# A change to a kernel

A Trainium2 kernel in Tile. Each change is traced through the code before it is run; then its result is given, and at the end why.

## The inputs

From the reference program:

~~~python
kernel_name = 'mk_gps_d4_gnn_r16_1f8160'
~~~

The reference program's inputs, by name, type and shape:

~~~text
x: float32 [3125, 256]
src: int32 [50000]
dst: int32 [50000]
edge_weight: float32 [50000]
L0_gnn_W: float32 [256, 256]
L0_gnn_att_src: float32 [4, 64]
L0_gnn_att_dst: float32 [4, 64]
L0_gnn_bias: float32 [256]
L0_gnn_gamma: float32 [256]
L0_gnn_beta: float32 [256]
L0_mix_w_qkv: float32 [256, 768]
L0_mix_b_qkv: float32 [768]
L0_mix_kln_g: float32 [32]
L0_mix_kln_b: float32 [32]
L0_mix_vln_g: float32 [32]
L0_mix_vln_b: float32 [32]
L0_mix_w1: float32 [256, 256]
L0_mix_b1: float32 [256]
L0_mix_w2: float32 [256, 256]
L0_mix_b2: float32 [256]
L0_ffn_gate_w: float32 [256, 8]
L0_ffn_gate_b: float32 [8]
L0_ffn_W1: float32 [8, 256, 512]
L0_ffn_b1: float32 [8, 512]
L0_ffn_W2: float32 [8, 512, 256]
L0_ffn_b2: float32 [8, 256]
L1_gnn_c1_w1: float32 [256, 256]
L1_gnn_c1_b1: float32 [256]
L1_gnn_c1_w2: float32 [256, 256]
L1_gnn_c1_b2: float32 [256]
L1_gnn_c1_g: float32 [256]
L1_gnn_c1_b: float32 [256]
L1_gnn_bn1_g: float32 [256]
L1_gnn_bn1_b: float32 [256]
L1_gnn_c2_w1: float32 [256, 256]
L1_gnn_c2_b1: float32 [256]
L1_gnn_c2_w2: float32 [256, 256]
L1_gnn_c2_b2: float32 [256]
L1_gnn_c2_g: float32 [256]
L1_gnn_c2_b: float32 [256]
L1_gnn_bn2_g: float32 [256]
L1_gnn_bn2_b: float32 [256]
L1_mix_W_qkv: float32 [256, 384]
L1_mix_W_out: float32 [128, 256]
L1_mix_b_out: float32 [256]
L1_ffn_Wg: float32 [256, 8]
L1_ffn_bg: float32 [8]
L1_ffn_bias: float32 [8]
L1_ffn_W1: float32 [8, 256, 512]
L1_ffn_b1: float32 [8, 512]
L1_ffn_W2: float32 [8, 512, 256]
L1_ffn_b2: float32 [8, 256]
L2_gnn_W: float32 [256, 256]
L2_gnn_att_src: float32 [8, 32]
L2_gnn_att_dst: float32 [8, 32]
L2_gnn_bias: float32 [256]
L2_gnn_gamma: float32 [256]
L2_gnn_beta: float32 [256]
L2_mix_W_qkv: float32 [256, 768]
L2_mix_b_qkv: float32 [768]
L2_mix_W_out: float32 [256, 256]
L2_mix_b_out: float32 [256]
L2_ffn_attention_mask: float32 [8, 1, 1, 256]
L2_ffn_wr: float32 [256, 1]
L2_ffn_br: float32 [1]
L2_ffn_w1: float32 [256, 1024]
L2_ffn_b1: float32 [1024]
L2_ffn_w2: float32 [1024, 256]
L2_ffn_b2: float32 [256]
L3_gnn_W1: float32 [256, 512]
L3_gnn_b1: float32 [512]
L3_gnn_W2: float32 [512, 512]
L3_gnn_b2: float32 [512]
L3_gnn_W3: float32 [512, 256]
L3_gnn_b3: float32 [256]
L3_mix_wq: float32 [256, 256]
L3_mix_wk: float32 [256, 256]
L3_mix_wv: float32 [256, 256]
L3_mix_wo: float32 [256, 256]
L3_mix_bo: float32 [256]
L3_mix_ln_k_g: float32 [64]
L3_mix_ln_k_b: float32 [64]
L3_mix_ln_v_g: float32 [64]
L3_mix_ln_v_b: float32 [64]
L3_ffn_Wr: float32 [256, 8]
L3_ffn_br: float32 [8]
L3_ffn_ln_g: float32 [8, 256]
L3_ffn_ln_b: float32 [8, 256]
L3_ffn_W1: float32 [8, 256, 1024]
L3_ffn_b1: float32 [8, 1024]
L3_ffn_W2: float32 [8, 1024, 256]
L3_ffn_b2: float32 [8, 256]
~~~

## The kernel

This version passes the check below. Parts that the changes do not touch are left out, as marked.

~~~python
import math
from contextlib import ExitStack
import concourse.bass as bass
import concourse.tile as tile
from concourse import bass_isa, mybir
from concourse._compat import with_exitstack
from concourse.masks import make_identity
F32 = mybir.dt.float32
BF16 = mybir.dt.bfloat16
I32 = mybir.dt.int32
AF = mybir.ActivationFunctionType
ALU = mybir.AluOpType
AX = mybir.AxisListType
ET = mybir.EngineType
PSUM = bass.MemoryType.PSUM
DRAM = bass.MemoryType.DRAM
P = 128
N = 3125
D = 256
NB = 25
NP = NB * P
LAST = N - (NB - 1) * P
BB = 5
E = 50000
EP, EC = 125, 400
NC = 391
NS = 416
G = 4
NE = 8
# ... lines 30 to 32 left out
LOW = -1e30
QS = NS // 4
# ... lines 35 to 38 left out
def bc(ap, shape):
    idx, full = [], []
    own = list(ap.shape)
    for n in shape:
        if n is None:
            idx.append(slice(None))
            full.append(own.pop(0))
        else:
            idx.append(None)
            full.append(n)
    assert not own
    return ap[tuple(idx)].to_broadcast(full)
class Net:
    def __init__(self, ctx, tc, a, out):
# ... lines 53 to 55 left out
        self.dram = ctx.enter_context(tc.tile_pool(name="dram", bufs=1, space=DRAM))
        self.ident = c.tile([P, P], F32, name="ident")
# ... lines 58 to 61 left out
        self.row = c.tile([P, 1], F32, name="row")
        nc.gpsimd.iota(self.row, pattern=[[0, 1]], base=0, channel_multiplier=1,
                       allow_small_or_imprecise_dtypes=True)
        self.before = c.tile([P, P], F32, name="before")
        nc.vector.tensor_scalar(self.before, self.cols, self.row, None, op0=ALU.is_lt)
        self.earlier = c.tile([P, P], F32, name="earlier")
        nc.vector.tensor_scalar(self.earlier, self.cols, self.row, None, op0=ALU.is_gt)
        self.real = c.tile([P, 1], F32, name="real")
        nc.vector.tensor_scalar(self.real, self.row, float(LAST), None, op0=ALU.is_lt)
# ... lines 71 to 77 left out
        self.ones = c.tile([P, P], F32, name="ones")
        nc.vector.memset(self.ones, 1.0)
        self.ones3 = c.tile([3, P], BF16, name="ones3")
# ... lines 81 to 85 left out
        with tc.tile_pool(name="zeros", bufs=1) as zp:
# ... lines 87 to 99 left out
    def plain(self, pool, name):
        w = self.a[name]
        t = pool.tile(list(w.shape), F32, name=name)
        self.nc.sync.dma_start(t, w)
        return t
    def rows(self, pool, name):
# ... lines 106 to 108 left out
        self.nc.sync.dma_start(t, bass.AP(tensor=w.tensor, offset=w.offset, ap=[[0, P], [1, n]]))
        return t
    def edges(self):
        nc, tc, c = self.nc, self.tc, self.ec
        self.src = c.tile([P, NS], I32, name="src")
        self.dl = c.tile([P, NS], F32, name="dl")
        self.ew = c.tile([P, NS], F32, name="ew")
        self.blk = c.tile([1, NS], I32, name="blk")
        self.dl_rows, self.lo_rows, self.hi_rows, self.lo2_rows, self.hi2_rows = (
            self.dram.tile([NS, P], BF16, name=n) for n in ("dl_rows", "lo_rows", "hi_rows", "lo2_rows", "hi2_rows"))
# ... lines 119 to 123 left out
        with tc.tile_pool(name="edge", bufs=1) as p:
# ... lines 125 to 152 left out
            with tc.tile_pool(name="bad_ps", bufs=1, space=PSUM) as ps:
# ... lines 154 to 158 left out
            with tc.If(unsorted > 0):
                half = self.dram.tile([E, 4], F32, name="half")
                self.sort_by(rec, P, "low", half)
                with tc.tile_pool(name="again", bufs=1) as ap:
# ... lines 163 to 165 left out
        with tc.tile_pool(name="slot", bufs=1) as p, tc.tile_pool(name="slot_ps", bufs=1, space=PSUM) as ps:
# ... lines 167 to 169 left out
            at = 4 * (P - 1) + 1
# ... lines 171 to 217 left out
            rows = p.tile([n, 3, 4, P], F32, name="rows")
# ... lines 219 to 238 left out
                q = ps.tile([P, NS], F32, name="tr", bufs=2)
# ... lines 240 to 247 left out
    def runs(self, dl, b):
        nc, tc, n = self.nc, self.tc, QS
        with tc.tile_pool(name="run", bufs=1) as p, tc.tile_pool(name="run_ps", bufs=1, space=PSUM) as ps:
            reset, pen, later = (self.marks[:, i] for i in range(3))
            before = p.tile([n, 4, P], F32, name="before")
            nc.vector.tensor_scalar(before, dl, 0.0, None, op0=ALU.is_lt)
            after = p.tile([n, 4, P], F32, name="after")
# ... lines 255 to 278 left out
            table = self.dram.tile([NS, P], F32, name="nodes")
# ... lines 280 to 306 left out
            at = p.tile([P, NB, P], F32, name="at")
# ... lines 308 to 321 left out
    def sort_by(self, rec, nk, what, to):
        nc, tc = self.nc, self.tc
        with tc.tile_pool(name="so", bufs=1) as p, tc.tile_pool(name="so2", bufs=2) as p2, \
                tc.tile_pool(name="so_ps", bufs=1, space=PSUM) as ps:
# ... lines 326 to 334 left out
            for b in range(nk):
                oh = p2.tile([EP, EC], F32, name="oh")
                nc.vector.tensor_scalar(oh, key, float(b), None, op0=ALU.is_equal, op1=ALU.add,
                                        accum_out=cnt[:, b:b + 1])
            after = p.tile([P, P], F32, name="after")
# ... lines 340 to 352 left out
            at = p.tile([EP, EC], F32, name="at")
            nc.vector.memset(at, 0.0)
            for b in range(nk):
                oh = p2.tile([EP, EC], F32, name="oh")
# ... lines 357 to 370 left out
    def stats(self, pool, x, nb, name, eps=EPS):
        nc = self.nc
        mv = pool.tile([P, nb, 2], F32, name=name + "mv")
        for i in range(nb):
# ... lines 375 to 377 left out
        rs = pool.tile([P, nb], F32, name=name + "rs")
        nc.scalar.activation(rs, mv[:, :, 1], AF.Sqrt, bias=self.eps, scale=1.0)
        nc.vector.reciprocal(rs, rs)
        return mv, rs
    def normed(self, out, x, mv, rs, i):
        self.nc.vector.tensor_scalar(out, x, mv[:, i, 0:1], rs[:, i:i + 1], op0=ALU.subtract, op1=ALU.mult)
    def to_T(self, ps, rows, out):
        nc = self.nc
        q = ps.tile([P, 2, P], F32, name="mm")
        for k in range(2):
            nc.tensor.transpose(q[:, k, :], rows[:, k * P:(k + 1) * P], self.ident)
        nc.any.tensor_copy(out, q)
# ... lines 390 to 399 stand in the diff
        for i, (l, r) in enumerate(mm):
            nc.tensor.matmul(q, l, r, start=(i == 0), stop=(i == len(mm) - 1))
    def norm_x(self, keep_xn=False, each=None, parts=False, turn=True):
        nc, tc = self.nc, self.tc
        with tc.tile_pool(name="ln", bufs=2) as p, tc.tile_pool(name="ln_ps", bufs=3, space=PSUM) as ps:
            for b in range(0, NB, BB):
                mv, rs = self.stats(p, lambda i: self.x[:, b + i, :], BB, "ln")
                xn = p.tile([P, BB, D], F32, name="xn")
                xT, at = self.xT, b
                if parts:
                    xT, at = p.tile([P, 2, BB * P], F32, name="xg"), 0
                for i in range(BB):
                    self.normed(xn[:, i, :], self.x[:, b + i, :], mv, rs, i)
                    if turn:
                        self.to_T(ps, xn[:, i, :], xT[:, :, (at + i) * P:(at + i + 1) * P])
                if keep_xn:
                    nc.vector.tensor_add(self.x[:, b:b + BB, :], self.x[:, b:b + BB, :], xn)
                if each is not None:
                    each(p, ps, b, xn, *([xT] if parts else []))
    def block_of(self, t, *engines):
        return self.nc.values_load(self.blk[0:1, t:t + 1], engines=engines, min_val=0, max_val=NB - 1,
                                   skip_runtime_bounds_check_because=IN_RANGE)
    def gather(self, out, table, t):
        self.nc.gpsimd.indirect_dma_start(
            out=out, out_offset=None, in_=table,
            in_offset=bass.IndirectOffsetOnAxis(ap=self.src[:, t:t + 1], axis=0))
    def one_hot(self, pool, g):
        oh = pool.tile([P, G, P], F32, name="oh")
        self.nc.vector.tensor_tensor(oh, bc(self.dl[:, g * G:(g + 1) * G], [None, None, P]),
                                     bc(self.cols, [None, G, None]), ALU.is_equal)
        return oh
    def add_to(self, agg, t, q, w):
        at = agg.rearrange("p t w -> p (t w)")[:, bass.ds(self.block_of(t, ET.DVE) * w, w)]
        self.nc.vector.tensor_tensor(at, at, q, ALU.add)
    def add_group(self, agg, g, q):
        for j in range(G):
            self.add_to(agg, g * G + j, q[j], agg.shape[2])
# ... lines 437 to 448 stand in the diff
                                            op0=ALU.is_equal, op1=ALU.mult)
            else:
                oh = self.one_hot(pool, g)
            if g:
                self.add_group(agg, g - 1, sums.pop(g - 1))
            sums[g] = self.sum_group(ps, oh, msg, w)
            if steps is not None:
                next(steps, None)
        self.add_group(agg, g, sums.pop(g))
    def sum_group(self, ps, oh, msg, w):
        n = 512 // w or 1
        out = []
        for j in range(G):
# ... lines 462 to 468 stand in the diff
        nc, tc = self.nc, self.tc
        kk = 2 if H > 4 else 1
        nh = (NB + kk - 1) // kk
        M = nh * H
# ... lines 473 to 478 stand in the diff
            rest = p.tile([P, kk, nh, H], F32, name="rest")
            if kk * nh > NB:
                nc.vector.memset(rest, 0.0)
            for k in range(kk):
                n = (NB - k + kk - 1) // kk
                nc.vector.tensor_copy(rest[:, k, :n, :], al[:, k::kk, :])
            rf = rest.rearrange("p k n h -> p k (n h)")
            for i in range(3):
# ... lines 487 to 492 stand in the diff
            mine = p.tile([P, 1], F32, name="mine")
            nc.vector.tensor_copy(mine, own)
            head = p.tile([P, 1], F32, name="head")
            nc.vector.scalar_tensor_tensor(head, mine, -float(H), self.row, op0=ALU.mult, op1=ALU.add)
# ... lines 497 to 499 left out
            for k in range(kk):
                nc.vector.tensor_scalar(which[:, k:k + 1], self.row, float(k * P), None, op0=ALU.add)
            wides = {}
            def wide(rows, g, n, name):
                if g % LG == 0:
                    t = p2.tile([P, LG * G * P], BF16, name=name, bufs=3)
                    r = rows[g * G:(g + LG) * G]
                    nc.sync.dma_start(t[:n], bass.AP(tensor=r.tensor, offset=r.offset, ap=[[0, n], [1, LG * G * P]]))
                    wides[name] = t
                return wides[name][:, (g % LG) * G * P:(g % LG + 1) * G * P]
            def look_up(g):
                lw, hw = wide(lo, g, P, "lw"), wide(hi, g, M, "hw")
                oh = p2.tile([P, kk, G * P], BF16, name="ohl")
                for k in range(kk):
                    nc.vector.tensor_scalar(oh[:, k, :], lw, which[:, k:k + 1], None, op0=ALU.is_equal)
                q = ps.tile([P, G * P], F32, name="q1")
                mm = [(k, i) for k in range(kk) for i in range(3)]
                for k, i in mm:
                    nc.tensor.matmul(q[:M], t3[:, k, i, :], oh[:, k, :], start=((k, i) == mm[0]),
                                     stop=((k, i) == mm[-1]))
                return hw, q
            def select(g, hw, q):
                pr = p2.tile([P, G * P], F32, name="pr")
                nc.vector.scalar_tensor_tensor(pr[:M], hw[:M], mine[:M], q[:M], op0=ALU.is_equal, op1=ALU.mult)
                q3 = ps.tile([H, G * P], F32, name="q3")
                nc.tensor.matmul(q3, pick[:M], pr[:M], start=True, stop=True)
# ... lines 526 to 545 stand in the diff
                nc.tensor.transpose(q, v[:, :, P - 1], self.ident[:QS, :QS])
# ... lines 547 to 562 stand in the diff
            nc.vector.tensor_tensor(over[:, 1:], ends[:, :NS - 1], self.links[:H, 1, 1:], ALU.add)
            q = ps.tile([QS, 4, H], F32, name="ov", bufs=1)
            for i in range(4):
                nc.tensor.transpose(q[:, i, :], over[:, i * QS:(i + 1) * QS], self.ident[:H, :H])
            ov = p.tile([QS, 4, H], F32, name="ovs")
            nc.vector.tensor_copy(ov, q)
            for i in range(4):
                r = p.tile([QS, P, H], F32, name="r", bufs=8 // H)
# ... lines 571 to 573 left out
                nc.sync.dma_start(segm[i * QS * P:(i + 1) * QS * P].rearrange("(t e) h -> t (e h)", e=P),
                                  r.rearrange("t e h -> t (e h)"))
    def gat(self, pool, pre, H, tiny, side, deg=None):
        nc, tc = self.nc, self.tc
        C = D // H
        W = D + H + (deg is not None)
# ... lines 580 to 583 left out
        bias, gamma = self.rows(pool, pre + "bias"), self.rows(pool, pre + "gamma")
# ... lines 585 to 592 left out
        al = pool.tile([P, 2, NB, H], F32, name="al")
        ase = pool.tile([P, NS, H], F32, name="ase")
        with tc.tile_pool(name="gat_ps", bufs=3, space=PSUM) as ps:
# ... lines 596 to 614 left out
        left = pool.tile([P, NB, 2, H], F32, name="left")
# ... lines 616 to 621 left out
        nc.vector.tensor_tensor(ws, al[:, 0], al[:, 1], ALU.add)
        nc.vector.scalar_tensor_tensor(ws, ws, 0.2, ws, op0=ALU.mult, op1=ALU.max)
        nc.vector.tensor_tensor(ws, ws, dm[:, :, 1, :], ALU.subtract)
        dmf = dm3.rearrange("p t s h k -> p (t s h k)")
        Z = 2
        ng = NS // G
        state = {}
        heads = agg[:, :, :D].rearrange("p t (h c) -> p t h c", h=H)
        with ExitStack() as own:
            steps = side(own)
            msgs = own.enter_context(tc.tile_pool(name="msgs", bufs=5))
            ps = own.enter_context(tc.tile_pool(name="gat_ps", bufs=1, space=PSUM))
            pds = [ps.tile([P, Z * G, 2, H, 3], F32, name=f"pd{i}") for i in range(2)]
            def terms(k):
                t0, n = k * Z * G, Z * G
                dr = pool.tile([P, n, P], BF16, name="dr")
                rows = self.dl_rows[t0:t0 + n]
                nc.sync.dma_start(dr, bass.AP(tensor=rows.tensor, offset=rows.offset, ap=[[0, P], [P, n], [1, P]]))
# ... lines 640 to 655 stand in the diff
                nc.vector.tensor_tensor(z, ase[:, t0:t0 + n, :], pd[:, :, 0, :], ALU.add)
                nc.vector.scalar_tensor_tensor(z, z, 0.2, z, op0=ALU.mult, op1=ALU.max)
                nc.vector.tensor_tensor(z, z, pd[:, :, 1, :], ALU.subtract)
                al_ = pool.tile([P, n, H], F32, name="alpha")
                nc.scalar.activation(al_, z, AF.Exp)
                state["w", k] = al_
            def fetch(g):
                msg = msgs.tile([P, G, W], F32, name="msg")
                for j in range(G):
                    self.gather(msg[:, j, :D], htab, g * G + j)
                state["msg", g] = msg
            def scale(g):
                msg = state["msg", g]
                al_ = state["w", g // Z][:, (g % Z) * G:(g % Z + 1) * G, :]
                mh = msg[:, :, :D].rearrange("p j (h c) -> p j h c", h=H)
                nc.vector.tensor_tensor(mh, mh, bc(al_, [None, None, None, C]), ALU.mult)
                nc.scalar.copy(msg[:, :, D:D + H], al_)
                if deg is not None:
                    nc.vector.memset(msg[:, :, D + H:], 1.0)
                state["oh", g] = self.one_hot(pool, g)
            def sums(g):
                oh, msg = state.pop(("oh", g)), state.pop(("msg", g))
# ... lines 678 to 737 left out
    def centre(self, pool, w, c):
        nc = self.nc
        v = w.rearrange("p k (h c) -> p k h c", c=c)
        m = pool.tile(list(v.shape[:3]), F32, name="cm")
        nc.vector.tensor_reduce(m, v, axis=AX.X, op=ALU.add)
        nc.vector.tensor_scalar(m, m, -1.0 / c, None, op0=ALU.mult)
        nc.vector.tensor_tensor(v, v, bc(m, [None, None, None, c]), ALU.add)
# ... lines 745 to 753 left out
    def through(self, pool, ps, wT, bd, w, own=False):
        nc, n = self.nc, wT.shape[1]
        aT = pool.tile([P, n, D], F32, name="aT")
        for j in range(n):
            q = ps.tile([P, 512], F32, name="mm")[:, :D]
            nc.tensor.matmul(q, bd[:, j, :], wT[:, j, :], start=True, stop=True)
            nc.scalar.copy(aT[:, j, :], q)
            if own:
                at = aT[:, j, j * P:(j + 1) * P]
                nc.vector.tensor_tensor(at, at, self.ident, ALU.add)
        m = pool.tile([P, 2, w.shape[2]], F32, name="through")
        for k in range(2):
            q = ps.tile([P, 512], F32, name="mm")[:, :w.shape[2]]
            for j in range(n):
                nc.tensor.matmul(q, aT[:, j, k * P:(k + 1) * P], w[:, j, :], start=(j == 0), stop=(j == n - 1))
            nc.scalar.copy(m[:, k, :], q)
        return m
    def key_values(self, mw, mp, ps, w, bias, gb, hc, bd, nb=BB):
        nc = self.nc
# ... lines 773 to 780 stand in the diff
        tot = ps.tile([1, 512], F32, name="tot", bufs=1)
        yield
        for b in range(0, NB, nb):
            kv = mp.tile([P, nb, 512], F32, name="kv")
            m = mp.tile([P, nb, ng], F32, name="m")
            for i in range(nb):
                q = ps.tile([P, 512], F32, name="mm")
                self.tok(q, self.xT, b + i, w, slice(D, 3 * D), bias=bias)
                nc.scalar.copy(kv[:, i, :], q)
                sq = mp.tile([P, 512], F32, name="sq")
                nc.scalar.activation(sq, q, AF.Square)
                nc.vector.tensor_reduce(m[:, i, :], sq.rearrange("p (h c) -> p h c", c=hc), axis=AX.X, op=ALU.add)
                yield
            nc.scalar.activation(m, m, AF.Sqrt, bias=self.eps, scale=1.0 / hc)
            nc.vector.reciprocal(m, m)
            for i in range(nb):
# ... lines 797 to 805 left out
        gk, bk, gv, bv = gb
# ... lines 807 to 820 left out
        nc.vector.tensor_scalar(nbv, bv, float(N), None, op0=ALU.mult)
        nc.vector.tensor_tensor(s3, s3, bc(nbv, [None, 2 * r, None]), ALU.add)
        nc.vector.tensor_scalar(sv, sv, bk, None, op0=ALU.mult)
        full = mw.tile([P, 2, P], F32, name="full")
        f3 = full.rearrange("p k (h c) -> p (k h) c", c=hc)
        nc.vector.tensor_tensor(f3, acc.rearrange("p k (h c) -> p (k h) c", c=hc), gvb, ALU.mult)
        for k in range(2):
            fk = full[:, k, :].rearrange("p (h c) -> p h c", c=hc)
            nc.vector.scalar_tensor_tensor(fk, bc(bv, [None, r, None]), sk[:, k:k + 1], fk, op0=ALU.mult, op1=ALU.add)
        nc.vector.scalar_tensor_tensor(full, full, gk, sv, op0=ALU.mult, op1=ALU.add)
        nc.vector.memset(bd, 0.0)
        for h in range(0, P, hc):
            nc.vector.tensor_scalar(bd[h:h + hc, :, h:h + hc], full[h:h + hc, :, h:h + hc], 1.0 / N, None, op0=ALU.mult)
        yield
    def mix0(self, mw, own):
        nc, tc = self.nc, self.tc
        mp = own.enter_context(tc.tile_pool(name="mix2", bufs=2))
        mz = own.enter_context(tc.tile_pool(name="mix1", bufs=1))
# ... lines 839 to 845 stand in the diff
        bd = mw.tile([P, 2, P], F32, name="bd")
        def steps():
            self.add_rows(mz, "L0_gnn_beta", "L0_mix_b2")
            wT = self.turned(mz, ps, w, 2, "wT")
            yield from self.key_values(mz, mp, ps, w, bias, gb, 32, bd)
            m = self.through(mz, ps, wT, bd, w1, own=True)
            yield
            q = ps.tile([P, 512], F32, name="mm")
            for j in range(2):
                nc.tensor.matmul(q[:, j:j + 1], bd[:, j, :], bq[:, j:j + 1], start=True, stop=True)
            t = mz.tile([P, 2], F32, name="bqd")
# ... lines 857 to 862 left out
            nc.vector.tensor_tensor(b1, b1, q[:, :2], ALU.add)
# ... lines 864 to 877 left out
    def mix1(self, mw, mp, ps):
        nc = self.nc
        pre = "L1_mix_"
        w, wo = self.weight(mw, pre + "W_qkv"), self.weight(mw, pre + "W_out")
        kT = mw.tile([P, NP], F32, name="kT")
        def steps():
# ... lines 884 to 897 left out
            for t in range(NB):
# ... lines 899 to 901 left out
                kv = mp.tile([P, 2, P], F32, name="kv")
# ... lines 903 to 916 left out
            for t in range(NB):
                q = ps.tile([P, 512], F32, name="mm")[:, :D]
                self.tok(q, self.xT, t, m)
# ... lines 920 to 922 left out
    def mix2(self, mw, own):
        nc, tc = self.nc, self.tc
        mp = own.enter_context(tc.tile_pool(name="mix2", bufs=2))
        mz = own.enter_context(tc.tile_pool(name="mix1", bufs=1))
# ... lines 927 to 942 stand in the diff
            nc.vector.memset(zero, 0.0)
            nc.tensor.matmul(acc.rearrange("p k f -> p (k f)"), self.ones[0:1, :], zero, start=True, stop=False)
            tot = ps.tile([1, D], F32, name="tot", bufs=1)
# ... lines 946 to 952 stand in the diff
                    nc.scalar.activation(qk[:, s, :], q[:, s * D:(s + 1) * D], AF.Square, accum_out=s2[:, s:s + 1])
                nc.vector.tensor_scalar(s2, s2, 1e-7, None, op0=ALU.add)
                nc.vector.reciprocal(s2, s2)
                sq = mp.tile([P, 2, D], F32, name="sq")
                nc.scalar.activation(sq[:, 0, :], qk[:, 0, :], AF.Square, scale=s2[:, 0:1], accum_out=fr[:, t, 1:2])
                nc.scalar.activation(sq[:, 1, :], qk[:, 1, :], AF.Square, scale=s2[:, 1:2])
# ... lines 959 to 965 stand in the diff
                    nc.tensor.matmul(acc[:, k, :], qk[:n, 1, k * P:(k + 1) * P], v[:n],
                                     start=False, stop=(t == NB - 1 and k == 1))
                nc.tensor.matmul(tot, self.ones[:n, 0:1], sq[:n, 1, :], start=(t == 0), stop=(t == NB - 1))
                yield
            ts = mz.tile([1, D], F32, name="ts")
            nc.scalar.copy(ts, tot)
            q = ps.tile([P, 512], F32, name="mm")
            for k in range(2):
                nc.tensor.matmul(q[:, k:k + 1], ts[:, k * P:(k + 1) * P], self.ones[0:1, 0:1], start=True, stop=True)
            nk = mz.tile([P, 2], F32, name="nk")
# ... lines 976 to 978 left out
            kv = mz.tile([P, 2, D], F32, name="kv")
            for k in range(2):
                nc.vector.tensor_scalar(kv[:, k, :], acc[:, k, :], nk[:, k:k + 1], 1.0 / math.sqrt(N),
# ... lines 982 to 987 left out
            kvT = self.turned(mz, ps, kv, 2, "kvT")
            ko = mz.tile([P, 2, D], F32, name="ko")
            for k in range(2):
# ... lines 991 to 993 left out
                nc.scalar.copy(ko[:, k, :], q)
            yield
            wvT = self.turned(mz, ps, w[:, :, 512:], 2, "wvT")
            vo = mz.tile([P, 2, D], F32, name="vo")
            for k in range(2):
                q = ps.tile([P, 512], F32, name="mm")[:, :D]
                for j in range(2):
                    nc.tensor.matmul(q, wvT[:, j, k * P:(k + 1) * P], wo[:, j, :], start=(j == 0), stop=(j == 1))
                nc.scalar.copy(vo[:, k, :], q)
# ... lines 1003 to 1010 stand in the diff
                for k in range(2):
                    q = ps.tile([P, 512], F32, name="mm")[:, :n]
                    self.feat(q, self.xT, s, n, w, k * P)
                    nc.scalar.activation(q2[:, k, :n], q, AF.Square, bias=bq[:, k:k + 1])
                yield
                for i in range(n // P):
# ... lines 1017 to 1023 stand in the diff
                    yield
        return steps()
    def mix3(self, mw, own, ps):
        tc = self.tc
        mp = own.enter_context(tc.tile_pool(name="mix2", bufs=2))
        mz = own.enter_context(tc.tile_pool(name="mix1", bufs=1))
        pre = "L3_mix_"
        w, wo = self.weight(mw, pre + "wqkv"), self.weight(mw, pre + "wo")
        gb = [self.plain(mw, pre + n) for n in ("ln_k_g", "ln_k_b")] + [self.rows(mw, pre + n) for n in ("ln_v_g", "ln_v_b")]
        bd = mw.tile([P, 2, P], F32, name="bd")
        def steps():
            self.add_rows(mz, "L3_gnn_b3", pre + "bo")
            wT = self.turned(mz, ps, w, 2, "wT")
            yield from self.key_values(mz, mp, ps, w, None, gb, 64, bd, nb=1)
            m = self.through(mz, ps, wT, bd, wo)
# ... lines 1039 to 1045 left out
    def split3(self, pool, src, n, name):
        nc = self.nc
        f = n // P
        v = pool.tile([P, f], F32, name="spv")
        nc.sync.dma_start(v, src.rearrange("(p f) -> p f", p=P))
        parts = pool.tile([P, 3, f], BF16, name="sp3")
        for k in range(3):
            nc.vector.tensor_copy(parts[:, k, :], v)
            if k < 2:
                nc.vector.tensor_tensor(v, v, parts[:, k, :], ALU.subtract)
        out = self.dram.tile([3, n], BF16, name=name)
        nc.sync.dma_start(out.rearrange("k (p f) -> p k f", p=P), parts)
        return out
    def mixture(self, pre, names, kind, gate, gate_b, H, act, twice=False, affine=None):
# ... lines 1060 to 1062 left out
        with tc.tile_pool(name="mo", bufs=1) as p:
# ... lines 1064 to 1068 left out
            with tc.tile_pool(name="spl", bufs=2) as sp:
                b1 = self.split3(sp, a[b1n].rearrange("e h -> (e h)"), NE * H, pre + "b1_3")
                b2d = self.split3(sp, a[b2n].rearrange("e h -> (e h)"), NE * D, pre + "b2_3")
            b2 = p.tile([3, NE * D], BF16, name="b2")
# ... lines 1073 to 1083 left out
            with tc.tile_pool(name="ro", bufs=1) as r1, tc.tile_pool(name="ro2", bufs=2) as r:
# ... lines 1085 to 1088 left out
                def route(pool, ps, b, xn, xT):
                    rows = xn
                    if twice:
                        rows = r.tile([P, BB, D], F32, name="x2")
# ... lines 1093 to 1121 left out
                    at = r.tile([P, BB, 2], F32, name="at")
# ... lines 1123 to 1185 left out
            with tc.tile_pool(name="sl3", bufs=3) as s3, tc.tile_pool(name="sl2", bufs=2) as s2, \
                    tc.tile_pool(name="pt", bufs=1, space=PSUM) as pt, \
                    tc.tile_pool(name="ph", bufs=2, space=PSUM) as ph:
                state = {}
                def load(t):
                    at = nc.values_load(rows_at[0:1, t:t + 1], engines=(ET.SP,), min_val=0,
# ... lines 1192 to 1254 left out
            with tc.tile_pool(name="co", bufs=8) as g:
# ... lines 1256 to 1264 left out
    def exps(self, pool, lg):
        nc, nb, n = self.nc, lg.shape[1], lg.shape[2]
# ... lines 1267 to 1272 left out
    def over_sum(self, pool, e, guard=False):
        nc, nb, n = self.nc, e.shape[1], e.shape[2]
# ... lines 1275 to 1282 left out
    def top2(self, pool, once, v):
        nc, nb, n = self.nc, v.shape[1], v.shape[2]
# ... lines 1285 to 1295 left out
    def layer0(self):
        nc, tc = self.nc, self.tc
        self.norm_x(keep_xn=True)
        with tc.tile_pool(name="mix", bufs=1) as mw:
            with tc.tile_pool(name="gnn", bufs=1) as gw, tc.tile_pool(name="gnn2", bufs=2) as gp:
                self.gat(Pools(gw, gp, GAT_ONE), "L0_gnn_", 4, 1e-16, lambda own: self.mix0(mw, own), deg=self.deg)
    def ffn0(self):
        self.mixture("L0_ffn_", ("W1", "b1", "W2", "b2"), "plain", "L0_ffn_gate_w", ["L0_ffn_gate_b"], 512, AF.Gelu)
    def batch_norm(self, pool, h, g, b, name):
# ... lines 1305 to 1312 left out
        nc.scalar.activation(sc, mv[:, :, 1], AF.Sqrt, bias=self.eps, scale=1.0)
# ... lines 1314 to 1318 left out
        return sc, sh
    def conv1(self, pool, ps, i, src, hT, steps):
# ... lines 1321 to 1327 stand in the diff
        nc.vector.memset(agg, 0.0)
        for b in range(0, NB, BB):
            hb = pool.tile([P, BB, D], F32, name="hb")
            for k in range(BB):
                q = ps.tile([P, 512], F32, name="mm")[:, :D]
                self.tok(q, src, b + k, w1, bias=b1)
                nc.scalar.activation(hb[:, k, :], q, AF.Relu)
            nc.sync.dma_start(tab[b * P:(b + BB) * P].rearrange("(t p) f -> p t f", p=P), hb)
        self.gather_sum(pool, ps, tab, D, agg, weighted=True, steps=steps)
        for s, n in SUPER:
# ... lines 1338 to 1340 left out
            for c in range(2):
                q = ps.tile([P, 512], F32, name="mm")[:, :n]
                self.feat(q, aT, 0, n, w2, c * P)
                nc.scalar.activation(hT[:, c, s:s + n], q, AF.Identity, bias=b2[:, c:c + 1])
# ... lines 1345 to 1347 left out
    def layer1(self):
        nc, tc = self.nc, self.tc
        self.norm_x()
        with tc.tile_pool(name="gnn", bufs=1) as gw, tc.tile_pool(name="gnn2", bufs=2) as gp, \
                tc.tile_pool(name="mix", bufs=1) as mw, tc.tile_pool(name="mix2", bufs=2) as mp, \
                tc.tile_pool(name="ps1", bufs=3, space=PSUM) as ps:
# ... lines 1354 to 1368 left out
            for t in range(NB):
                q = ps.tile([P, 512], F32, name="mm")[:, :D]
                for k in range(2):
                    nc.tensor.transpose(q[:, k * P:(k + 1) * P], hT[:, k, t * P:(t + 1) * P], self.ident)
                self.add_x(t, q)
    def ffn1(self):
        self.mixture("L1_ffn_", ("W1", "b1", "W2", "b2"), "chosen", "L1_ffn_Wg", ["L1_ffn_bg", "L1_ffn_bias"], 512,
                     AF.Relu)
    def layer2(self):
        nc, tc = self.nc, self.tc
        self.norm_x()
        with tc.tile_pool(name="mix", bufs=1) as mw:
            with tc.tile_pool(name="gnn", bufs=1) as gw, tc.tile_pool(name="gnn2", bufs=2) as gp:
                self.gat(Pools(gw, gp, GAT_ONE), "L2_gnn_", 8, 0.0, lambda own: self.mix2(mw, own))
    def ffn2(self):
        nc, tc = self.nc, self.tc
        keep = N // 2 - 1
        KS = -(-keep // P)
# ... lines 1387 to 1393 stand in the diff
            def each(lp, ps, b, xn):
                nc.scalar.copy(xn_all[:, b:b + BB, :], xn)
# ... lines 1396 to 1409 left out
            with tc.tile_pool(name="rk", bufs=1) as r, tc.tile_pool(name="rk2", bufs=2) as r2, \
                    tc.tile_pool(name="rk_ps", bufs=2, space=PSUM) as ps:
# ... lines 1412 to 1468 left out
                _, larger = before(both[:, 0], "l")
                place, _ = before(both[:, 1], "e")
# ... lines 1471 to 1476 left out
                place, _ = before(sel, "s")
                at = r.tile([P, NB], F32, name="at")
# ... lines 1479 to 1494 left out
            with tc.tile_pool(name="ks", bufs=1) as k1, tc.tile_pool(name="ks2", bufs=2) as k2, \
                    tc.tile_pool(name="ks_ps", bufs=2, space=PSUM) as ps:
# ... lines 1497 to 1517 left out
            with tc.tile_pool(name="co", bufs=8) as g:
# ... lines 1519 to 1525 left out
    def gcn3(self):
        nc, tc = self.nc, self.tc
        with tc.tile_pool(name="gnn", bufs=1) as gw, tc.tile_pool(name="gnn2", bufs=2) as gp:
            di = gw.tile([P, NB], F32, name="di")
# ... lines 1530 to 1532 left out
            tabs = [self.dram.tile([NP, n], F32, name=f"L3_tab{i}") for i, n in enumerate((256, 512, 256))]
            def store(i, b, n, rows):
                nc.sync.dma_start(tabs[i][b * P:(b + n) * P].rearrange("(t p) f -> p t f", p=P), rows)
            agg = gw.tile([P, NB, 512], F32, name="agg")
            flat = agg.rearrange("p t f -> p (t f)")
            half = flat[:, :NB * D].rearrange("p (t f) -> p t f", f=D)
            def first(p, ps, b, xn):
                nc.vector.tensor_tensor(half[:, b:b + BB, :], xn, bc(di[:, b:b + BB], [None, None, D]), ALU.mult)
                store(0, b, BB, half[:, b:b + BB, :])
            self.norm_x(each=first)
            with tc.tile_pool(name="ps3", bufs=2, space=PSUM) as ps, tc.tile_pool(name="mix", bufs=1) as mw, \
                    ExitStack() as own:
# ... lines 1545 to 1551 stand in the diff
                    nc.vector.tensor_scalar(z, half[:, t, :], di[:, t:t + 1], None, op0=ALU.mult)
                    zT = gp.tile([P, 2, P], F32, name="zT")
                    self.to_T(ps, z, zT)
                    q = ps.tile([P, 512], F32, name="mm")
                    self.tok(q, zT, 0, w1, bias=b1)
# ... lines 1557 to 1599 left out
    def tile(self, shape, dtype, name, **more):
        long = name in self.names or name.startswith("L")
        return (self.long if long else self.short).tile(shape, dtype, name=name, **more)
@with_exitstack
def tile_gps(ctx: ExitStack, tc: tile.TileContext, a: dict, out: bass.AP):
    net = Net(ctx, tc, a, out)
    net.deg = net.c.tile([P, NB], F32, name="deg")
    with tc.tile_pool(name="edges", bufs=1) as net.ec:
        with tc.tile_pool(name="runs", bufs=1) as net.rc, tc.tile_pool(name="xT", bufs=1) as xp:
            net.edges()
            net.xT = xp.tile([P, 2, NP], F32, name="xT")
            for f in (net.layer0, net.ffn0, net.layer1, net.ffn1, net.layer2, net.ffn2):
                f()
        with tc.tile_pool(name="xT", bufs=1) as xp:
            net.xT = xp.tile([P, 2, NP], F32, name="xT")
            net.layer3()
    net.xT = None
    net.ffn3()
    net.store()
def laid_out(inputs):
# ... lines 1620 to 1627 left out
    def parts(v):
# ... lines 1629 to 1637 left out
    for n, hc in (("L0_mix_kln_", 32), ("L3_mix_ln_k_", 64)):
# ... lines 1639 to 1669 left out
~~~

## The check

Each version is built for the chip and then run in the instruction-level simulator with its race detector on. The run must end, and the outputs must be finite and agree with the reference within bounds. A version can fail by a data race, a semaphore race, a deadlock, NaN or inf, wrong values, a read of memory that it has not written, or a refusal by the build. The simulator fills memory that was never written with NaN and refuses most reads of bytes that still belong to an earlier tile. Tile gives a tile its slot at its first write; tiles of one tag take their slots in the order in which the code first writes them, while other ready work may be reordered; a deadlock over slots is found when the kernel is built.

## Change 1, to the kernel above

~~~diff
--- before.py
+++ after.py
@@ -390,10 +390,33 @@
     def tok(self, q, xT, t, w, cols=slice(None), bias=None):
         nc, nk = self.nc, w.shape[1]
         if bias is not None:
-            nc.tensor.matmul(q, self.ones[0:1, :], bias, start=True, stop=False)
+            nc.tensor.matmul(q, self.ones3, bias, start=True, stop=False)
         for k in range(nk):
             nc.tensor.matmul(q, xT[:, k, t * P:(t + 1) * P], w[:, k, cols],
                              start=(k == 0 and bias is None), stop=(k == nk - 1))
+    def three(self, row, out, left, parts, name):
+        nc = self.nc
+        for k in range(3):
+            v = left if k else row
+            nc.vector.tensor_copy(parts[:, k, :], v)
+            if k < 2:
+                nc.vector.tensor_tensor(left, v, parts[:, k, :], ALU.subtract)
+        d = self.dram.tile(list(parts.shape), BF16, name=name)
+        nc.sync.dma_start(d, parts)
+        nc.sync.dma_start(out, d.rearrange("o k f -> (o k) f"))
+        return out
+    def three_of(self, pool, name):
+        w = self.a[name]
+        f = w.shape[-1]
+        d = self.split3(pool, w.rearrange("o f -> (o f)"), f, name + "_3d")
+        t = pool.tile([3, f], BF16, name=name + "_3")
+        self.nc.sync.dma_start(t, d)
+        return t
+    def row_of_three(self, pool, name):
+        w = self.a[name]
+        t = pool.tile([3, w.shape[-1]], F32, name=name)
+        self.nc.sync.dma_start(t[0:1], w)
+        return t
     def feat(self, q, xT, s, n, w, f0, more=()):
         nc = self.nc
         mm = [(w[:, k, f0:f0 + P], xT[:, k, s:s + n]) for k in range(w.shape[1])] + list(more)
@@ -437,12 +460,16 @@
     def gather_sum(self, pool, ps, table, w, agg, weighted=False, steps=None):
         nc = self.nc
         sums = {}
+        n = 1024 // w
         for g in range(NS // G):
-            msg = pool.tile([P, G, w], F32, name="msg", bufs=3)
+            msg = []
             for j in range(G):
-                self.gather(msg[:, j, :], table, g * G + j)
+                if j % n == 0:
+                    m = pool.tile([P, n, w], F32, name="msg", bufs=7)
+                self.gather(m[:, j % n, :], table, g * G + j)
+                msg.append(m[:, j % n, :])
             if weighted:
-                oh = pool.tile([P, G, P], F32, name="oh")
+                oh = pool.tile([P, G, P], F32, name="oh", bufs=3)
                 for j in range(G):
                     t = g * G + j
                     nc.vector.tensor_scalar(oh[:, j, :], self.cols, self.dl[:, t:t + 1], self.ew[:, t:t + 1],
@@ -462,7 +489,7 @@
             if j % n == 0:
                 q = ps.tile([P, 512], F32, name="g", bufs=4)
             r = q[:, (j % n) * w:(j % n + 1) * w]
-            self.nc.tensor.matmul(r, oh[:, j, :], msg[:, j, :], start=True, stop=True)
+            self.nc.tensor.matmul(r, oh[:, j, :], msg[j], start=True, stop=True)
             out.append(r)
         return out
     def source_terms(self, pool, al, H, ase, segm):
@@ -473,6 +500,10 @@
         lo, hi = ((self.lo_rows, self.hi_rows), (self.lo2_rows, self.hi2_rows))[kk - 1]
         rows = self.dram.tile([H, NS, P], F32, name=f"terms{H}")
         BG, LG = 1, 2
+        tab = self.dram.tile([NP, H], F32, name=f"tab{H}")
+        nc.sync.dma_start(tab.rearrange("(t p) h -> p t h", p=P), al)
+        for t in range(3 * QS, NS):
+            self.gather(ase[:, t, :], tab, t)
         with tc.tile_pool(name="st", bufs=1) as p, tc.tile_pool(name="st2", bufs=2) as p2, \
                 tc.tile_pool(name="st_ps", bufs=2, space=PSUM) as ps:
             t3 = p.tile([P, kk, 3, M], BF16, name="t3")
@@ -487,6 +518,11 @@
                 nc.vector.tensor_copy(t3[:, :, i, :], rf)
                 if i < 2:
                     nc.vector.tensor_tensor(rf, rf, t3[:, :, i, :], ALU.subtract)
+            far = p.tile([P, 2, QS], F32, name="far")
+            dl = self.dl[:, 3 * QS:]
+            nc.vector.tensor_scalar(far[:, 0], dl, 0.0, LOW, op0=ALU.is_lt, op1=ALU.mult)
+            nc.vector.tensor_scalar(far[:, 1], dl, float(P), LOW, op0=ALU.is_ge, op1=ALU.mult)
+            nc.vector.tensor_tensor(far[:, 0], far[:, 0], far[:, 1], ALU.add)
             own = p.tile([P, 1], I32, name="own")
             nc.gpsimd.iota(own, pattern=[[0, 1]], base=0, channel_multiplier=1)
             nc.vector.tensor_scalar(own, own, H.bit_length() - 1, None, op0=ALU.logical_shift_right)
@@ -526,20 +562,30 @@
                 if g % BG == 0:
                     self._out = p2.tile([H, BG * G * P], F32, name="outr")
                 nc.scalar.copy(self._out[:, (g % BG) * G * P:(g % BG + 1) * G * P], q3)
-                if g % BG == BG - 1 or g == NS // G - 1:
+                if g % BG == BG - 1:
                     s, n = g // BG * BG * G, (g % BG + 1) * G
                     nc.sync.dma_start(rows[:, s:s + n].rearrange("h t e -> h (t e)"), self._out[:, :n * P])
             reset, pen, later = (self.marks[:, i] for i in range(3))
             vals, ends = {}, p.tile([H, NS], F32, name="ends")
             def scan(i):
                 v = p.tile([QS, H, P], F32, name=f"v{i}")
-                nc.sync.dma_start(v, rows[:, i * QS:(i + 1) * QS].rearrange("h t e -> t h e"))
-                nc.vector.tensor_tensor(v, v, bc(pen[:, i], [None, H, None]), ALU.add)
+                part = ase[:, i * QS:(i + 1) * QS, :]
+                if i < 3:
+                    nc.sync.dma_start(v, rows[:, i * QS:(i + 1) * QS].rearrange("h t e -> t h e"))
+                    nc.vector.tensor_tensor(v, v, bc(pen[:, i], [None, H, None]), ALU.add)
+                else:
+                    nc.vector.tensor_tensor(part, part, bc(far[:, 0], [None, None, H]), ALU.add)
                 for h0 in range(0, H, 4):
-                    q = ps.tile([P, 4, QS], F32, name="tr")
+                    q = ps.tile([P, 512], F32, name="tr")
                     for h in range(4):
-                        nc.tensor.transpose(q[:, h, :], v[:, h0 + h, :], self.ident[:QS, :QS])
-                    nc.scalar.copy(ase[:, i * QS:(i + 1) * QS, h0:h0 + 4], q.rearrange("p h t -> p t h"))
+                        if i < 3:
+                            nc.tensor.transpose(q[:, h * QS:(h + 1) * QS], v[:, h0 + h, :], self.ident[:QS, :QS])
+                        else:
+                            nc.tensor.transpose(q[:QS, h * P:(h + 1) * P], part[:, :, h0 + h], self.ident)
+                    if i < 3:
+                        nc.scalar.copy(part[:, :, h0:h0 + 4], q[:, :4 * QS].rearrange("p (h t) -> p t h", h=4))
+                    else:
+                        nc.scalar.copy(v[:, h0:h0 + 4, :], q[:QS].rearrange("t (h e) -> t h e", h=4))
                 for h in range(H):
                     nc.vector.tensor_tensor_scan(v[:, h, :], reset[:, i], v[:, h, :], LOW, ALU.add, ALU.max)
                 q = ps.tile([H, QS], F32, name="ce", bufs=1)
@@ -547,16 +593,19 @@
                 nc.vector.tensor_copy(ends[:, i * QS:(i + 1) * QS], q)
                 vals[i] = v
             held = {}
-            for g in range(NS // G + 1):
-                if g < NS // G:
+            ng = 3 * QS // G
+            for g in range(ng + 1):
+                if g < ng:
                     held[g] = look_up(g)
                 if g:
                     select(g - 1, *held.pop(g - 1))
                 done = g * G
-                for i in range(4):
-                    if (i + 1) * QS <= done - 3 * G < (i + 1) * QS + G and i < 3:
+                for i in range(2):
+                    if (i + 1) * QS <= done - 3 * G < (i + 1) * QS + G:
                         scan(i)
-            scan(3)
+                if g == ng - 4:
+                    scan(3)
+            scan(2)
             nc.vector.tensor_tensor_scan(ends, self.links[:H, 0, :], ends, LOW, ALU.add, ALU.max)
             over = p.tile([H, NS], F32, name="over")
             nc.vector.memset(over[:, 0:1], LOW)
@@ -640,16 +689,19 @@
                 ohT = pool.tile([P, n, P], BF16, name="ohT")
                 nc.vector.tensor_scalar(ohT, dr, self.row, None, op0=ALU.is_equal)
                 pd = pds[k % 2]
-                state["pd", k] = pd, ohT
+                rows = pool.tile([P, n, 6 * H], BF16, name="stage")
+                for j in range(n):
+                    at = self.block_of(t0 + j, ET.Activation) * (6 * H)
+                    nc.scalar.copy(rows[:, j, :], dmf[:, bass.ds(at, 6 * H)])
+                state["pd", k] = pd, ohT, rows
             def look(k, i):
-                pd, ohT = state["pd", k]
+                pd, ohT, rows = state["pd", k]
                 for j in range(i * G, (i + 1) * G):
-                    at = self.block_of(k * Z * G + j, ET.PE) * (6 * H)
-                    nc.tensor.matmul(pd[:, j].rearrange("p s h k -> p (s h k)"), ohT[:, j, :],
-                                     dmf[:, bass.ds(at, 6 * H)], start=True, stop=True)
+                    nc.tensor.matmul(pd[:, j].rearrange("p s h k -> p (s h k)"), ohT[:, j, :], rows[:, j, :],
+                                     start=True, stop=True)
             def weights(k):
                 t0, n = k * Z * G, Z * G
-                pd4, _ = state.pop(("pd", k))
+                pd4 = state.pop(("pd", k))[0]
                 pd = pool.tile([P, n, 2, H], F32, name="pds")
                 nc.vector.tensor_reduce(pd, pd4, axis=AX.X, op=ALU.add)
                 z = pool.tile([P, n, H], F32, name="z")
@@ -773,8 +825,13 @@
         ng = 512 // hc
         self.centre(mw, w[:, :, D:], hc)
         if bias is not None:
-            self.centre(mw, bias[:, None, :], hc)
+            self.centre(mw, bias[0:1, None, :], hc)
         acc = ps.tile([P, 2, P], F32, name="acc", bufs=1)
+        if bias is not None:
+            kv = mp.tile([P, nb, 512], F32, name="kv")
+            left = kv[0:1, 0, :]
+            parts = kv[0:1].rearrange("o n f -> o (n f)").bitcast(BF16)[:, 1024:2560].rearrange("o (k f) -> o k f", k=3)
+            bias = self.three(bias[0:1], bias.bitcast(BF16)[:, :512], left, parts, "kv_b3")
         zero = mw.tile([1, D], F32, name="zero")
         nc.vector.memset(zero, 0.0)
         nc.tensor.matmul(acc.rearrange("p k f -> p (k f)"), self.ones[0:1, :], zero, start=True, stop=False)
@@ -839,7 +896,7 @@
         ps = own.enter_context(tc.tile_pool(name="mix_ps", bufs=2, space=PSUM))
         pre = "L0_mix_"
         w = self.weight(mw, pre + "w_qkv")
-        bias = self.plain(mw, pre + "b_kv")
+        bias = self.row_of_three(mw, pre + "b_kv")
         gb = [self.plain(mw, pre + n) for n in ("kln_g", "kln_b")] + [self.rows(mw, pre + n) for n in ("vln_g", "vln_b")]
         bq, b1 = self.plain(mw, pre + "b_q"), self.plain(mw, pre + "b1")
         w1, w2 = self.weight(mw, pre + "w1"), self.weight(mw, pre + "w2")
@@ -927,16 +984,22 @@
         ps = own.enter_context(tc.tile_pool(name="mix_ps", bufs=2, space=PSUM))
         pre = "L2_mix_"
         w, wo = self.weight(mw, pre + "W_qkv"), self.weight(mw, pre + "W_out")
-        bias, bq, bv = self.plain(mw, pre + "b_qkv"), self.plain(mw, pre + "b_q"), self.plain(mw, pre + "b_v")
+        bias, bq, bv = self.row_of_three(mw, pre + "b_qkv"), self.plain(mw, pre + "b_q"), self.plain(mw, pre + "b_v")
         fr = mw.tile([P, NB, 2], F32, name="fr")
         def steps():
             self.add_rows(mz, "L2_gnn_beta", pre + "b_out")
             self.centre(mz, w[:, :, :512], D)
-            self.centre(mz, bias[:, None, :512], D)
+            self.centre(mz, bias[0:1, None, :512], D)
             q = ps.tile([P, 512], F32, name="mm")
             for k in range(2):
-                nc.tensor.matmul(q[:, k:k + 1], bias[:, k * P:(k + 1) * P], self.ones[0:1, 0:1], start=True, stop=True)
+                nc.tensor.matmul(q[:, k:k + 1], bias[0:1, k * P:(k + 1) * P], self.ones[0:1, 0:1], start=True, stop=True)
             nc.vector.tensor_copy(bq, q[:, :2])
+            def room():
+                return mp.tile([P, 2, 512], F32, name="q2")[0:1].rearrange("o k f -> o (k f)")
+            bias3 = bias.bitcast(BF16)
+            for f, n in ((0, 512), (512, 256)):
+                parts = room().bitcast(BF16)[:, :3 * n].rearrange("o (k f) -> o k f", k=3)
+                self.three(bias[0:1, f:f + n], bias3[:, f:f + n], room()[:, :n], parts, f"qkv_b3_{f}")
             yield
             acc = ps.tile([P, 2, D], F32, name="acc", bufs=1)
             zero = mz.tile([1, 512], F32, name="zero")
@@ -946,7 +1009,7 @@
             for t in range(NB):
                 n = LAST if t == NB - 1 else P
                 q = ps.tile([P, 512], F32, name="mm")
-                self.tok(q, self.xT, t, w, slice(0, 512), bias=bias[:, :512])
+                self.tok(q, self.xT, t, w, slice(0, 512), bias=bias3[:, :512])
                 qk = mp.tile([P, 2, D], F32, name="qk")
                 s2 = mp.tile([P, 2], F32, name="s2")
                 for s in range(2):
@@ -959,7 +1022,7 @@
                 nc.vector.tensor_copy(fr[:, t, 0:1], s2[:, 0:1])
                 yield
                 q = ps.tile([P, 512], F32, name="mm")[:, :D]
-                self.tok(q, self.xT, t, w, slice(512, 768), bias=bias[:, 512:])
+                self.tok(q, self.xT, t, w, slice(512, 768), bias=bias3[:, 512:768])
                 v = mp.tile([P, D], F32, name="vv")
                 nc.scalar.activation(v, q, AF.Copy, scale=s2[:, 1:2])
                 for k in range(2):
@@ -1003,8 +1066,10 @@
             q = ps.tile([P, 512], F32, name="mm")[0:1, :D]
             for j in range(2):
                 nc.tensor.matmul(q, bv[:, j:j + 1], wo[:, j, :], start=(j == 0), stop=(j == 1))
-            bo = mz.tile([1, D], F32, name="bo")
-            nc.scalar.copy(bo, q)
+            bo = mz.tile([3, D], F32, name="bo")
+            nc.scalar.copy(bo[0:1], q)
+            parts = room().bitcast(BF16)[:, :3 * D].rearrange("o (k f) -> o k f", k=3)
+            bo3 = self.three(bo[0:1], bo.bitcast(BF16)[:, :D], room()[:, :D], parts, "out_b3")
             yield
             for s, n in SUPER:
                 q2 = mp.tile([P, 2, 512], F32, name="q2")
@@ -1017,7 +1082,7 @@
                     t = s // P + i
                     q = ps.tile([P, 512], F32, name="mm")
                     self.tok(q[:, :D], q2, i, ko)
-                    self.tok(q[:, D:], self.xT, t, vo, bias=bo)
+                    self.tok(q[:, D:], self.xT, t, vo, bias=bo3)
                     self.add_x(t, q[:, D:])
                     nc.vector.scalar_tensor_tensor(self.x[:, t, :], q[:, :D], fr[:, t, 0:1], self.x[:, t, :],
                                                    op0=ALU.mult, op1=ALU.add)
@@ -1321,7 +1386,7 @@
         nc = self.nc
         pre = f"L1_gnn_c{i}_"
         w1, w2 = self.weight(pool, pre + "w1"), self.weight(pool, pre + "w2")
-        b1, b2 = self.plain(pool, pre + "b1"), self.plain(pool, pre + "b2")
+        b1, b2 = self.three_of(pool, pre + "b1"), self.plain(pool, pre + "b2")
         g, be = self.plain(pool, pre + "g"), self.plain(pool, pre + "b")
         tab = self.dram.tile([NP, D], F32, name=pre + "tab")
         agg = pool.tile([P, NB, D], F32, name="agg")
@@ -1387,7 +1452,7 @@
         pre = "L2_ffn_"
         with tc.tile_pool(name="kept", bufs=1) as p:
             w1, w2 = self.weight(p, pre + "w1"), self.weight(p, pre + "w2")
-            b1, b2 = self.plain(p, pre + "b1"), self.plain(p, pre + "b2")
+            b1, b2 = self.plain(p, pre + "b1"), self.three_of(p, pre + "b2")
             xn_all = p.tile([P, NB, D], F32, name="xn_all")
             wt = p.tile([P, NB], F32, name="wt")
             wr, br = self.rows(p, pre + "wr"), self.rows(p, pre + "br")
@@ -1545,7 +1610,7 @@
                 steps = self.mix3(mw, own, ps)
                 pre = "L3_gnn_"
                 w1, w2, w3 = (self.weight(gw, pre + f"W{i}") for i in (1, 2, 3))
-                b1, b2 = self.plain(gw, pre + "b1"), self.plain(gw, pre + "b2")
+                b1, b2 = self.three_of(gw, pre + "b1"), self.plain(gw, pre + "b2")
                 self.gather_sum(gp, ps, tabs[0], D, half, steps=steps)
                 for t in reversed(range(NB)):
                     z = gp.tile([P, D], F32, name="z")
~~~

### Trace

1. The hunks, in order.
- `tok`: the bias matmul takes `self.ones3` ([3, P] BF16) as lhsT. New helpers `three`, `three_of`, `row_of_three`.
- `gather_sum`: tag "msg" becomes [P, n, w], n = 1024 // w, bufs=7; "oh" gets bufs=3.
- `sum_group`: reads `msg[j]`.
- `source_terms`: new DRAM `tab{H}`, gathers into `ase[:, 312:416]`, new `far`, `scan(3)` built from `ase`, "tr" becomes [P, 512], loop over ng = 78.
- `terms`/`look`/`weights`: `dmf` slices staged by ScalarE into BF16 tag "stage".
- `key_values`, `mix0`: bias split in three, scratch from tag "kv".
- `mix2`: `room()` scratch from tag "q2"; `bias3`, `bo3`.
- `conv1`, `ffn2`, `gcn3`: b1, b2, b1 through `three_of`.

2. `tok` callers. Does each printed caller with a bias now pass three BF16 rows? `key_values` passes the result of `three`, [3, 512] BF16. `mix2` passes `bias3[:, :512]`, `bias3[:, 512:768]` and `bo3`. `conv1` and `gcn3` pass `three_of` tiles, which its DMA from the `split3` tile fills completely. `mix3` passes None. `gcn3`'s b2 stays F32 and `ffn2`'s b1 too; their uses are left out. The fill of `ones3` is also left out.

3. `key_values` scratch, nb = 5. `kv` is [P, 5, 512] F32, 10240 bytes a partition. `left` is F32 0..511 of partition 0, bytes 0..2047. `parts` is BF16 1024..2559, bytes 2048..5119. The two are disjoint. For k=0, `parts[0]` comes from `row` and `left = row - parts[0]`; k=1 and k=2 read `left`, first written at k=0 and updated at k=1. The output `bias.bitcast(BF16)[:, :512]` covers bytes 0..1023 of partitions 0..2 and overwrites the F32 row, whose last read is the k=0 subtract. The DMA follows `d`, which follows `parts[2]`, which follows `left`. This "kv" tile is released after the DMA into `d`, before loop tile 1 needs its slot in a 2-slot tag.

4. `mix2` aliasing. Does the first split destroy input of the second? For f=0 the output is BF16 0..511, bytes 0..1023, F32 columns 0..255. For f=512 the input is F32 512..767, bytes 2048..3071, untouched. Its output BF16 512..767 is bytes 1024..1535, F32 256..383, already read at f=0. The `bq` matmuls read F32 0..255 before the overwrite in trace order, a write-after-read on one tile. For `bo`, the output is bytes 0..511 on three partitions, all written by the DMA before `tok` reads them.

5. `room()` slots, tag "q2", bufs=2. Each split makes two tiles: `parts` first, `left` second, written in that order. f=0 takes both slots. `parts` holds 3·512 BF16 = 3072 of 4096 bytes. f=512 needs both released: `left` after the k=2 copy, `parts` after the DMA into `d`. Neither release needs a later "q2" tile, so no cycle forms. The pair for `bo3` is released the same way before the SUPER loop's `q2`.

6. `gather_sum`. w=256: n=4, one tile per group. w=512: n=2, j=0,1 in one tile, j=2,3 in the next, two live of seven. Each slot is 4 KiB, 28 KiB in all, against 12 or 24 KiB before. In layer1 "msg" grows 16 KiB and "oh" 2 KiB. The pool totals rest on left-out lines and cannot be formed. `tile(..., name="oh", bufs=3)` sits only on the weighted path; `one_hot` asks for "oh" without bufs. In layer1 the printed call is `weighted=True`, so the printed lines show no clash within one pool.

7. New gathers. `tab` is [3200, H], written whole from `al` by one DMA. t runs 312..415 and reads rows `src[:, t]`. Padded slots need an in-range `src`; its writer is left out, though `fetch` gathers `htab` with the same columns. If `al` holds unwritten rows past node 3125, that depends on lines 596 to 614, also left out; `rest` already copies all of `al`.

8. Loop schedule, QS=104, ng=78, done = 4g. scan(0) needs 104 ≤ 4g−12 < 108, so g=29; selects 0..28 have written t < 116, covering 0..103. scan(1) needs 208 ≤ 4g−12 < 212, so g=55; selects up to 54 cover t < 220. scan(3) runs at g=74. At g=78 select(77) writes t 308..311, then scan(2) reads 208..311. `wide` at g=76 loads rows 304..311 with LG=2, and g=77 takes the second half. With BG=1 the condition `g % BG == BG - 1` is always true, so the removed clause removes no store. All four parts of `ends` and `vals` exist before the final scan.

9. scan(3) values. `part` is [P, 104, H]; `far[:, 0]` is [P, 104], broadcast over H. It is LOW where dl < 0 or dl ≥ 128 and zero otherwise (0·LOW = −0.0). At most one term is LOW, so the sum is finite. Is this the same mask as `pen`? `pen` comes from `runs`; `before = dl < 0` and an `after` tile suggest so, but lines 255 to 278 are left out.

10. scan(3) transposes. Input `part[:, :, h0 + h]` is [128, 104] with step H, identity [128, 128], output `q[:104, h·128:(h+1)·128]`, F32. Four fill 512 columns, one bank. The Trainium skill, "PSUM — Partial Sum Buffer", states that `first_mm` clears bits and not data, so the four packed results survive. The copy reads `q[:QS]`, all written, into `v[:, h0:h0+4, :]`, layout t, h, e, as the DMA path gives. For i<3 the outputs cover columns 0..415 and the copy reads `q[:, :4 * QS]`. "tr" was 1664 bytes padded to a bank and stays one bank. Banks: q1 2, q3 2, tr 2, ce 1, ov 1, total 8, unchanged.

11. Staging. `rows` is [P, 8, 6H] BF16, 768 bytes at H=8. ScalarE copies `dmf[:, ds(at, 6H)]` with the register loaded for `ET.Activation`, the engine that uses it. The dynamic offset is on the SBUF source, not a PSUM output. `dmf` was the moving operand against BF16 `ohT`; its dtype is declared in left-out lines, and its k axis of 3 matches a BF16 split, for which the copy is exact. Tag "stage" is not shown in `GAT_ONE`; in the short pool it has two slots and lives from `terms(k)` to `look(k, ·)`, the same span as `ohT`. Whether `terms` runs further ahead is decided in lines 678 to 737, left out; `pds[k % 2]` limits it to two. Eight loads per `terms` move from PE registers to ScalarE registers, each consumed by the next copy.

12. Weighing. No printed line shows a certain fault. The scan schedule's index ranges, the aliasing and the scratch slots' lifetimes close. Open risks are SBUF space (layer1 +18 KiB, `three_of` scratch, and `gat` growth), the match of `far` with `pen`, and register pressure on ScalarE. The care to borrow "kv" and "q2" as scratch shows space is tight, so a build refusal ranks first among possible failures. The riskiest new access is the BF16 overwrite of `bias` in `mix2`, closed by the f=512 input lying at bytes 2048..3071, outside both outputs. A pass is forecast.

Verdict before the run: it passes the check (chance of passing: 66 in 100).

### Result

The version passed the check. It also gave the right result on a Trainium2 chip.

## Why change 1 passed

A near version read memory that it had not written, or went out of bounds:

~~~text
RuntimeError: Attempt to read data for sbuf tensor L0_mix_b_kv_6370 (id: 969) accessed memory that's potentially conflicting with
  - xn_4408 (line 430, id: 613)
~~~

From that version to this one:

~~~diff
--- before.py
+++ after.py
@@ -826,5 +826,5 @@
         self.centre(mw, w[:, :, D:], hc)
         if bias is not None:
-            self.centre(mw, bias[:, None, :], hc)
+            self.centre(mw, bias[0:1, None, :], hc)
         acc = ps.tile([P, 2, P], F32, name="acc", bufs=1)
         if bias is not None:
~~~

The exposed place is the new bias tile. `row_of_three` allocates `[3, w.shape[-1]]` but loads only `t[0:1]`. Partitions 1 and 2 get their first write from the last DMA of `three`, and only over `bias.bitcast(BF16)[:, :512]`, bytes 0..1023.

The deciding rule comes from the check, and the message shows it applied: most reads of bytes that still belong to an earlier tile are refused. Every F32 read of the tile must therefore stay on partition 0. `self.centre(mw, bias[0:1, None, :], hc)` does, as does `three(bias[0:1], ...)`. `tok` reads three partitions only after that DMA, and only the 512 BF16 columns it wrote.

The near version kept `bias[:, None, :]`, which spans all three partitions. The message names the tensor `L0_mix_b_kv_6370` and the earlier owner `xn_4408`, likely the `xn` of `norm_x`, whose pool closes before `mix0` allocates. It names no instruction; the reader is likely `tensor_reduce(m, v, ...)`, the first read in `centre`.

The same slice stood in the kernel before the change. There `plain` sized the tile as `list(w.shape)` and its DMA filled all of it.

The near version on a chip: not run.

The trace in hindsight. Steps 3 to 5 (aliasing and scratch slots) and step 8 (scan schedule) carried the forecast, and their counts hold. The trace never set down that `row_of_three` leaves partitions 1 and 2 unwritten, and never checked the `centre` read, so it missed the risk that broke the near version.

Steps 2, 6, 7, 9 and 11 rested on left-out lines. Step 11's "`pds[k % 2]` limits it to two" was a guess, since `terms` does not write `pd`.

The result settles SBUF space, ScalarE registers and the "stage" slots. It settles the range of `src` for these inputs, and shows no harm from `far` against `pen` on them.

To carry over. When a change gives a tile more partitions than its load writes, list every existing read that slices it with `:` on the partition axis and check that each is narrowed to the written rows or follows the write that fills the rest.
